# A change to a kernel

A Trainium2 kernel in raw Bass. Each change is traced through the code before it is run; then its result is given, and at the end why.

## The inputs

From the reference program:

~~~python
kernel_name = 'mk_decoder_preln_d2_seqx_r8_7bdd04'
~~~

The reference program's inputs, by name, type and shape:

~~~text
x: float32 [2, 512, 128]
ctx_1024: float32 [2, 154, 128]
L0_attn_w_qkv: float32 [3072, 128]
L0_attn_w_out: float32 [128, 1024]
L0_xattn_Wq: float32 [128, 128]
L0_xattn_bq: float32 [128]
L0_xattn_Wk: float32 [128, 128]
L0_xattn_bk: float32 [128]
L0_xattn_Wv: float32 [128, 128]
L0_xattn_bv: float32 [128]
L0_xattn_Wo: float32 [128, 128]
L0_xattn_bo: float32 [128]
L0_ffn_w_gate: float32 [352, 128]
L0_ffn_w_up: float32 [352, 128]
L0_ffn_w_down: float32 [128, 352]
L1_attn_Wq: float32 [6, 128, 128]
L1_attn_bq: float32 [6, 128]
L1_attn_Wk: float32 [6, 128, 128]
L1_attn_bk: float32 [6, 128]
L1_attn_Wv: float32 [6, 128, 128]
L1_attn_bv: float32 [6, 128]
L1_attn_Wo: float32 [6, 128, 128]
L1_attn_bo: float32 [6, 128]
L1_attn_omega: float32 [6, 8, 8]
L1_attn_g1: float32 [6, 128]
L1_attn_be1: float32 [6, 128]
L1_attn_W1: float32 [6, 128, 512]
L1_attn_bf1: float32 [6, 512]
L1_attn_W2: float32 [6, 512, 128]
L1_attn_bf2: float32 [6, 128]
L1_attn_g2: float32 [6, 128]
L1_attn_be2: float32 [6, 128]
L1_xattn_Wq: float32 [128, 128]
L1_xattn_bq: float32 [128]
L1_xattn_Wk: float32 [128, 128]
L1_xattn_bk: float32 [128]
L1_xattn_Wv: float32 [128, 128]
L1_xattn_bv: float32 [128]
L1_xattn_Wo: float32 [128, 128]
L1_xattn_bo: float32 [128]
L1_ffn_Wqkv: float32 [6, 128, 3072]
L1_ffn_q_scale: float32 [6, 64]
L1_ffn_k_scale: float32 [6, 64]
L1_ffn_Wo: float32 [6, 1024, 128]
L1_ffn_ln_g: float32 [6, 128]
L1_ffn_ln_b: float32 [6, 128]
L1_ffn_W1: float32 [6, 128, 682]
L1_ffn_b1: float32 [6, 682]
L1_ffn_W2: float32 [6, 341, 128]
L1_ffn_b2: float32 [6, 128]
~~~

## The kernel

This version passes the check below. Parts that the changes do not touch are left out, as marked.

~~~python
import math
from contextlib import ExitStack, contextmanager
import concourse.bass as bass
from concourse import mybir
F32 = mybir.dt.float32
BF16 = mybir.dt.bfloat16
ALU = mybir.AluOpType
ACT = mybir.ActivationFunctionType
AX = mybir.AxisListType.X
B, T, C = 2, 512, 128
N = B * T
NT = T // 128
S = 154
SH = S // 2
H, D = 16, 64
NP = H // 2
WIN = 32
INNER = H * D
# ... lines 19 to 21 left out
HS, DS = 16, 8
# ... lines 23 to 26 left out
NEG = -1e30
STAGE = 6
LAST = 'ABCDEF'[STAGE - 1]
class Signal:
    every = []
    def __init__(self, book, name, sem):
        self.book = book.setdefault(name, {"key": {}, "per": {}})
        self.sem, self.name, self.n = sem, name, 0
        self.loop = None
        Signal.every.append(self)
    def mark(self, key=None):
        self.n += 1
        if key is not None:
            self.book["key"][key] = (Loop.now, self.n)
        return self.sem, 1
    def value(self, loop, n):
        if loop is None:
            return n
        per = self.book["per"].get(loop, 0)
        if Loop.now == loop:
            return Loop.reg * per + n if per else n
        return n + (LAYERS - 1) * per
    def at(self, key):
        loop, n = self.book["key"].get(key, (None, 1))
        return self.sem, self.value(loop, n)
# ... lines 52 to 54 left out
def layers(eng, name, trips=LAYERS):
    before = {s: s.n for s in Signal.every}
    with eng.Fori(0, trips) as reg:
# ... lines 58 to 60 left out
        if s.n != n:
            s.book["per"][name] = s.n - n
            s.n = n + trips * (s.n - n)
# ... lines 64 to 69 stand in the diff
        def sg(name):
            return Signal(book, name, c.enter_context(nc.semaphore(name)))
        def raw(name):
            return c.enter_context(nc.semaphore(name))
        ps = c.enter_context(nc.psum_tensor("ps", [128, 8, 512], F32))
        x = sb("x", [128, N])
# ... lines 76 to 82 stand in the diff
        sq = sb("sq", [128, B, T])
        rs = sb("rs", [128, B, T])
        xn = sb("xn", [128, B, T])
        big = sb("big", [128, 38000])
# ... lines 87 to 100 left out
        full = [sg(f"full{k}") for k in range(8)]
        free = [sg(f"free{k}") for k in range(8)]
        taken = [Signal(book, f"taken{k}", None) for k in range(8)]
        dve_step, act_step, pool_step = sg("dve_step"), sg("act_step"), sg("pool_step")
        const_in, stored = raw("const_in"), raw("stored")
        centred, squared, rooted, normed = sg("centred"), sg("squared"), sg("rooted"), sg("normed")
        x_new = sg("x_new")
        S_ = {}
        def take(pe, *banks):
            for k in banks:
                t = taken[k]
                per = t.book["per"].get(Loop.now, 0) if Loop.now else 0
                v = (Loop.reg * per + t.n) if per else t.n
                if t.n > 0:
                    pe.wait_ge(free[k].sem, v)
                t.mark()
# ... lines 117 to 122 stand in the diff
            if center:
                take(pe, bank)
                pe.matmul(ps[:, bank, :], mean_m[:, :], src, start=True, stop=True).then_inc(*full[bank].mark((key, b, "mean")))
            pe.wait_ge(*squared.at((key, b)))
            take(pe, bank)
            pe.matmul(ps[:, bank, :], mean_m[:, :], sq[:, b, :], start=True, stop=True).then_inc(*full[bank].mark((key, b, "var")))
        def norm_dve(dve, key, b, bank, src, center=True, out_=None):
            if center:
                dve.wait_ge(*full[bank].at((key, b, "mean")))
                dve.tensor_tensor(xc[:, b, :], src, ps[:, bank, :], ALU.subtract).then_inc(*centred.mark((key, b)))
                dve.wait_ge(*centred.at((key, b)))
            dve.wait_ge(*rooted.at((key, b)))
            dve.tensor_tensor(xn[:, b, :] if out_ is None else out_, xc[:, b, :] if center else src, rs[:, b, :],
                              ALU.mult).then_inc(*normed.mark((key, b)))
        def norm_act(act, key, b, bank, src, eps, center=True, wait=()):
            if center:
                act.wait_ge(*centred.at((key, b)))
                act.sem_inc(free[bank].mark()[0], 1)
                act.activation(sq[:, b, :], xc[:, b, :], ACT.Square).then_inc(*squared.mark((key, b)))
            else:
                for w in wait:
                    act.wait_ge(*w)
                act.activation(sq[:, b, :], src, ACT.Square).then_inc(*squared.mark((key, b)))
            act.wait_ge(*full[bank].at((key, b, "var")))
            step(act, act_step, act.activation(rs[:, b, :], ps[:, bank, :], ACT.Ln, bias=eps5[:, eps:eps + 1]))
            act.sem_inc(free[bank].mark()[0], 1)
            act.activation(rs[:, b, :], rs[:, b, :], ACT.Exp, scale=-0.5).then_inc(*rooted.mark((key, b)))
        ar = Area()
        Wqkv = ar(5, INNER)
        Wo = ar(NP, C)
        QT = ar(NP, T)
        KT = ar(NP, T)
        V = ar(NT, INNER)
# ... lines 156 to 169 stand in the diff
        b1 = ar(6)
# ... lines 171 to 250 stand in the diff
                    last = pe.matmul(ps[:, 6, :], Wo[:, p, :], OT[:, p, :], start=p == 0, stop=p == NP - 1)
# ... lines 252 to 404 stand in the diff
            else:
                pe.wait_ge(*shifted.at(("F1", b)))
        cols = lambda b: slice(T * b, T * b + T)
        fix = sb("fix", [128, 3100])
        fat = [0]
        def keep(*dims):
# ... lines 411 to 413 left out
            assert fat[0] <= 3100, fat[0]
# ... lines 415 to 437 left out
        PE_ = a2(HS, S)
# ... lines 439 to 452 left out
        qb = a2(3, 88)
        eg = a2(2, I0)
        q_ready, k_ready, vv_ready = sg("q_ready"), sg("k_ready"), sg("vv_ready")
# ... lines 456 to 464 stand in the diff
            pe.matmul(ps[:, 0, :], w[:, 0, :], xn[:, b, :], start=True, stop=True).then_inc(*full[0].mark((key, b, "q")))
            take(pe, 1)
            pe.matmul(ps[:, 1, 0:S], w[:, 1, :], ctxT[:, b, :], start=True, stop=True).then_inc(*full[1].mark((key, b, "k")))
            take(pe, 2)
            for hf in range(2):
                last = pe.matmul(ps[0:SH, 2, 128 * hf:128 * hf + 128], ctxT[:, b, SH * hf:SH * hf + SH], w[:, 2, :],
                                 start=True, stop=True)
            last.then_inc(*full[2].mark((key, b, "v")))
        def qkv_act(act, key, b, bias):
            act.wait_ge(*full[0].at((key, b, "q")))
            act.activation(qt, ps[:, 0, :], ACT.Identity, bias=bias[:, 0:1]).then_inc(*q_ready.mark((key, b)))
            read(act, 0, q_ready, (key, b))
            act.wait_ge(*full[1].at((key, b, "k")))
            act.activation(kt, ps[:, 1, 0:S], ACT.Identity, bias=bias[:, 1:2]).then_inc(*k_ready.mark((key, b)))
            read(act, 1, k_ready, (key, b))
            act.wait_ge(*full[2].at((key, b, "v")))
            src = ps[0:SH, 2, 0:256].rearrange("p (a c) -> p a c", a=2)
            if key == "B":
                ins = act.activation(vt[0:SH, :, :], src, ACT.Copy)
            else:
                src = ps[0:SH, 2, 0:256].rearrange("p (a d) -> p a d", d=DS)
                ins = act.activation(vt1.rearrange("p a (h d) -> p (a h) d", d=9)[0:SH, :, 0:DS], src, ACT.Copy)
            ins.then_inc(*vv_ready.mark((key, b)))
            read(act, 2, vv_ready, (key, b))
        def out_pe(pe, key, b, w, src, wait):
            pe.wait_ge(*wait)
            take(pe, 3)
            pe.matmul(ps[:, 3, :], w, src, start=True, stop=True).then_inc(*full[3].mark((key, b, "y")))
        def out_dve(dve, key, b, bias, bank=3):
            dve.wait_ge(*full[bank].at((key, b, "y")))
            dve.scalar_tensor_tensor(x[:, cols(b)], ps[:, bank, :], bias, x[:, cols(b)], ALU.add, ALU.add)\
                .then_inc(*x_new.mark((key, b)))
            read(dve, bank, x_new, (key, b))
        def b_pe(pe):
            for b in range(B):
                norm_pe(pe, "B1", b, b, x[:, cols(b)], wait=(x_new.at(("A", b)),))
# ... lines 501 to 527 left out
        def b_act(act):
            for b in range(B):
                norm_act(act, "B1", b, b, None, 0)
            for b in range(B):
                qkv_act(act, "B", b, Bb)
                for t in range(NT + 1):
# ... lines 534 to 537 left out
                    if t > 0:
# ... lines 539 to 541 left out
                        act.activation(pt2[0:SH, u % 2, 0:256], ps[0:SH, k, 0:256], ACT.Copy).then_inc(*b_turn.mark((b, u)))
                        read(act, k, b_turn, (b, u))
                act.wait_ge(*full[2].at(("B", b, "o")))
                act.activation(ctxo, ps[:, 2, :], ACT.Identity, bias=Bb[:, 2:3]).then_inc(*b_ctx.mark(("B", b)))
                read(act, 2, b_ctx, ("B", b))
        def b_dve(dve):
            for b in range(B):
                norm_dve(dve, "B1", b, b, x[:, cols(b)])
            for b in range(B):
                for t in range(NT + 1):
                    if t < NT:
# ... lines 553 to 558 left out
                        for r in range(TOPK // 8):
                            src = sc_[:, i, :] if r == 0 else rem[:, i, :]
# ... lines 561 to 747 left out
        def e_act(act):
            for b in range(B):
                norm_act(act, "E1", b, b, None, 0)
            for b in range(B):
                qkv_act(act, "E", b, Eb)
                for t in range(NT):
                    for h in range(HS):
# ... lines 755 to 758 left out
                        ins = act.activation(PE_[:, h, :], ps[:, k, S * j:S * j + S], ACT.Exp, bias=mx[:, 1, h:h + 1], scale=DS ** -0.5)
# ... lines 760 to 833 left out
        def d_pe_layer(pe, L):
            pe.wait_ge(d_loaded, L * (16 * 7) + 16 * 7)
            pe.wait_ge(*d_om.at("om"))
            for b in range(B):
# ... lines 838 to 855 left out
                for ch in range(3):
                    take(pe, ch)
                    sl = slice(128 * ch, 128 * ch + 128)
# ... lines 859 to 869 left out
                for ch in range(NT):
                    sl = slice(128 * ch, 128 * ch + 128)
# ... lines 872 to 972 left out
        def d_dve_layer(dve, L):
# ... lines 974 to 977 left out
            for b in range(B):
                dve.wait_ge(*d_om.at("om"))
                dve.sem_inc(d_in.mark(b)[0], 1)
                for ch in range(3):
                    k = 3 + ch
                    dve.wait_ge(*full[k].at(("D", b, "st", ch)))
                    ins = dve.tensor_tensor(st[:, ch, :], ps[:, k, 0:144], own, ALU.mult)
                    if ch > 0:
                        step(dve, dve_step, ins)
                        ins = dve.tensor_tensor(st[:, ch, :], st[:, ch - 1, :], st[:, ch, :], ALU.add)
# ... lines 988 to 1029 left out
                dve.tensor_tensor(x[:, cols(b)], x[:, cols(b)], o[:, cols(b)], ALU.add).then_inc(*x_new.mark(("D", b)))
# ... lines 1031 to 1049 left out
        def f_pe_layer(pe, L):
# ... lines 1051 to 1055 left out
            for b in range(B):
                pe.wait_ge(*affine.at(("F", b)))
                for i, (c0, m) in enumerate(DIC):
                    for j in range(2):
                        k = 2 * i + j
                        take(pe, k)
                        pe.matmul(ps[0:m, k, :], W1[:, DI * j + c0:DI * j + c0 + m], xn[:, b, :], start=True, stop=True)\
                            .then_inc(*full[k].mark(("F", b, "f", k)))
# ... lines 1064 to 1067 left out
                last.then_inc(*full[6].mark(("F", b, "f2")))
        def f_pe(pe):
            for b in range(B):
                norm_pe(pe, "F0", b, b, x[:, cols(b)], wait=(x_new.at(("E", b)),))
# ... lines 1072 to 1074 left out
        def f_act_layer(act, L):
# ... lines 1076 to 1078 left out
            for b in range(B):
                act.wait_ge(*normed.at(("F1", b)))
                act.activation(xn[:, b, :], xn[:, b, :], ACT.Identity, bias=lng[:, 1:2], scale=lng[:, 0:1]).then_inc(*affine.mark(("F", b)))
            for b in range(B):
                for i, (c0, m) in enumerate(DIC):
                    k = 2 * i + 1
                    act.wait_ge(*full[k].at(("F", b, "f", k)))
                    if b == 1:
                        act.wait_ge(*f_mul.at((0, i)))
                    act.activation(fg[0:m, i, :], ps[0:m, k, :], ACT.Gelu, bias=b1[0:m, 3 + i:4 + i]).then_inc(*gg.mark((b, i)))
# ... lines 1089 to 1101 left out
        def f_dve_layer(dve, L):
            dve.wait_ge(fa_loaded, L * 48 + 48)
            for j in range(4):
                ins = dve.tensor_scalar(tab[:, j, :], tab0[:, j, :], scl[:, j:j + 1], None, ALU.mult)
# ... lines 1106 to 1109 left out
            for b in range(B):
                dve.wait_ge(*x_new.at(("F", b)))
# ... lines 1112 to 1116 left out
            for b in range(B):
                for i, (c0, m) in enumerate(DIC):
                    k = 2 * i
                    dve.wait_ge(*full[k].at(("F", b, "f", k)))
                    dve.wait_ge(*gg.at((b, i)))
                    if b == 1:
                        dve.wait_ge(*full[6].at(("F", 0, "f2")))
# ... lines 1124 to 1126 left out
                dve.wait_ge(*full[6].at(("F", b, "f2")))
                dve.scalar_tensor_tensor(x[:, cols(b)], ps[:, 6, :], lng[:, 2:3], x[:, cols(b)], ALU.add, ALU.add).then_inc(*x_new.mark(("Ff", b)))
                read(dve, 6, x_new, ("Ff", b))
            dve.sem_inc(f_used.mark("layer")[0], 1)
        def f_dve(dve):
            step(dve, dve_step, dve.memset(xsh[:, :, :], 0.0))
            step(dve, dve_step, dve.memset(P, 0.0))
            for b in range(B):
                norm_dve(dve, "F0", b, b, x[:, cols(b)])
                dve.tensor_copy(aside[:, b, :], x[:, cols(b)]).then_inc(*x_new.mark(("aside", b)))
                dve.wait_ge(*x_new.at(("aside", b)))
                dve.wait_ge(*normed.at(("F0", b)))
                dve.tensor_copy(x[:, cols(b)], xn[:, b, :]).then_inc(*x_new.mark(("F0", b)))
                dve.wait_ge(*x_new.at(("F0", b)))
            dve.wait_ge(f_const, 48)
            with layers(dve, "F") as L:
                f_dve_layer(dve, L)
            for b in range(B):
                dve.wait_ge(*x_new.at(("Ff", b)))
# ... lines 1146 to 1152 stand in the diff
        def ff_weights(sp, l):
            for dst, name in ((W1, "F_w1"), (W2.rearrange("p a b -> p (a b)"), "F_w2"), (b1, "F_b1"), (lng[:, 0:2], "F_ln"), (lng[:, 2:3], "F_b2")):
                sp.dma_start(dst, A[name][bass.ds(l * 128, 128), :]).then_inc(ff_loaded, 16)
        def f_sp(sp):
            sp.wait_ge(*x_new.at(("E", 1)))
            for dst, name in ((tab0, "tabF"), (seg, "seg"), (spread, "spread")):
                sp.dma_start(dst, A[name]).then_inc(f_const, 16)
            fa_weights(sp, 0)
            ff_weights(sp, 0)
            with layers(sp, "F", LAYERS - 1) as L:
                sp.wait_ge(*x_new.at(("F", 1)))
# ... lines 1164 to 1167 left out
        def load(eng, dst, src, sem):
            eng.dma_start(dst, src).then_inc(sem, 16)
        n_const = 18 * 16
        @block.sync
        def _(sp):
# ... lines 1173 to 1182 left out
            sp.wait_ge(*x_new.at((LAST if STAGE < 6 else "F_end", 1)))
# ... lines 1184 to 1186 left out
        def _(pe):
# ... lines 1188 to 1204 left out
        def _(act):
# ... lines 1206 to 1224 left out
        def _(dve):
# ... lines 1226 to 1231 left out
            attn_dve(dve, "A", False)
# ... lines 1233 to 1238 left out
            if STAGE >= 5:
                e_dve(dve)
            if STAGE >= 6:
# ... lines 1242 to 1248 stand in the diff
def swapped(w):
    w = w.reshape(*w.shape[:-1], H, 2, D // 2)
    return w[..., ::-1, :].reshape(*w.shape[:-3], INNER)
# ... lines 1252 to 1255 left out
def more(a, f, np):
# ... lines 1257 to 1263 left out
    for j, n in enumerate(("gate", "up")):
        for ch in range(3):
            part = f("L0_ffn_w_" + n)[128 * ch:128 * ch + 128]
# ... lines 1267 to 1289 left out
    a["F_wo"] = rows(g("Wo").reshape(L, NP, 128, C).transpose(0, 2, 1, 3).reshape(L, 128, NP * C))
    sw = lambda v: np.concatenate([v[:, D // 2:], v[:, :D // 2]], 1)
# ... lines 1292 to 1294 left out
    def parts(v):
        z = np.zeros((L, 3 * 128, v.shape[2]), np.float32)
        z[:, :DI] = v
        return z.reshape(L, 3, 128, -1).transpose(0, 2, 1, 3)
    a["F_w2"] = rows(parts(g("W2")).reshape(L, 128, 3 * C))
# ... lines 1300 to 1311 stand in the diff
    import concourse.bacc as bacc
    from concourse.bass_utils import run_bass_kernel_spmd as run
    f = lambda name: np.asarray(inp[name])
    a = {}
    a["x"] = f("x").reshape(N, C).T
    a["mean_m"] = np.full((128, 128), 1 / 128, np.float32)
    a["ident"] = np.eye(128, dtype=np.float32)
# ... lines 1319 to 1325 stand in the diff
    a["eps5"] = e
    half = np.arange(0, D, 2, dtype=np.float32)
    freqs = np.arange(T, dtype=np.float32)[:, None] * (1.0 / 10000.0 ** (half / D)).astype(np.float32)[None, :]
    cos, sin = np.cos(freqs).T, np.sin(freqs).T
    cos2 = np.concatenate([cos] * 4, 0)
    sin2 = np.concatenate([-sin, sin] * 2, 0)
    a["tab0"] = np.stack([cos2, sin2, cos2, sin2], 1).astype(np.float32)
    base = (half + 0.4 * D) / (1.4 * D)
    power = (np.arange(T, dtype=np.float32) - T // 2) / (WIN // 2)
    sc = (base[:, None] ** power[None, :]).astype(np.float32)
    sc = np.concatenate([sc] * 4, 0)
# ... lines 1337 to 1342 left out
    for turn in range(2):
        nc = bacc.Bacc("TRN2", target_bir_lowering=False, num_devices=1)
        A = {k: nc.dram_tensor(f"in_{k}", v.shape, mybir.dt.from_np(v.dtype), kind="ExternalInput").ap() for k, v in a.items()}
# ... lines 1346 to 1349 left out
~~~

## The check

Each version is built for the chip and then run in the instruction-level simulator with its race detector on. The run must end, and the outputs must be finite and agree with the reference within bounds. A version can fail by a data race, a semaphore race, a deadlock, NaN or inf, wrong values, a read of memory that it has not written, or a refusal by the build. The simulator fills memory that was never written with NaN and refuses most reads of bytes that still belong to an earlier tile.

## Change 1, to the kernel above

~~~diff
--- before.py
+++ after.py
@@ -64,6 +64,7 @@
     Loop.now = None
 def build(nc, A, out, book, stage=99):
     Signal.every = []
+    nc.disable_value_cache = True
     with ExitStack() as c:
         def sb(name, shape, dt=F32):
             return c.enter_context(nc.sbuf_tensor(name, shape, dt))
@@ -76,7 +77,7 @@
         mean_m = sb("mean_m", [128, 128])
         ident = sb("ident", [128, 128])
         identb = sb("identb", [128, 128], BF16)
-        band = sb("band", [128, 160], BF16)
+        band = sb("band", [128, 480], BF16)
         ones = sb("ones", [1, 128])
         eps5 = sb("eps5", [128, 4])
         xc = sb("xc", [128, B, T])
@@ -117,6 +118,9 @@
         def step(eng, sgn, ins, extra=None):
             ins.then_inc(*sgn.mark(("step", sgn.n)))
             eng.wait_ge(*sgn.at(("step", sgn.n - 1)))
+        def read(eng, bank, sgn, key):
+            eng.wait_ge(*sgn.at(key))
+            eng.sem_inc(free[bank].mark()[0], 1)
         def norm_pe(pe, key, b, bank, src, wait=(), center=True):
             for w in wait:
                 pe.wait_ge(*w)
@@ -156,14 +160,15 @@
         OT = ar(NP, T)
         tab0 = ar(4, T)
         tab = ar(4, T)
-        P = ar(2, 2, 256)
-        PT = ar(2, 2, 256)
+        P = ar(3, 4, 256)
+        PT = ar(2, 4, 128)
+        PTb = ar(2, 4, 32)
+        knr = ar(2, T)
         tmp = ar(4, T)
         sqh = ar(4, T)
-        rk = ar(T)
         rq = ar(NT, H)
-        seg = ar(NP, H)
-        spread = ar(NP, 128)
+        seg = ar(2)
+        spread = ar(128)
         scl = ar(4)
         W1 = ar(2 * DI)
         W2 = ar(3, C)
@@ -171,80 +176,89 @@
         fg = QT[:, 0:3, :]
         fh = QT[:, 3:6, :]
         lng = ar(3)
-        nm = sb("nm", [128, 2, 8])
+        nm = sb("nm", [128, 3, 16])
         QKV = ("q", "r", "k", "s")
         wsel = {"q": 0, "k": 1, "v": 2, "r": 3, "s": 4}
         roped, raised, v_ready, k_sq, q_sq = sg("roped"), sg("raised"), sg("v_ready"), sg("k_sq"), sg("q_sq")
         part1, part2 = sg("part1"), sg("part2")
         k_norm, q_norm, k_raised = sg("k_norm"), sg("q_norm"), sg("k_raised")
+        guarded, turned_b = sg("guarded"), sg("turned_b")
         topped, exped, scaled, turned, merged = sg("topped"), sg("exped"), sg("scaled"), sg("turned"), sg("merged")
         tabs_ready, gated, shifted = sg("tabs_ready"), sg("gated"), sg("shifted")
         attn_loaded, ffn_loaded = raw("attn_loaded"), raw("ffn_loaded")
+        UNITS = 2 * NP
+        def unit(u):
+            return u // 2, 2 * (u % 2), 2 * (u % 2)
         def attn_pe(pe, key, src, l2):
             for b in range(B):
                 src_ready(pe, key, b)
-                for p in range(NP):
-                    for j, w in enumerate(QKV):
-                        take(pe, j)
-                        pe.matmul(ps[:, j, :], Wqkv[:, wsel[w], 128 * p:128 * p + 128], src(b), start=True, stop=True)\
-                            .then_inc(*full[j].mark((key, b, p)))
+                for p in range(NP + 1):
+                    if p < NP:
+                        for j, w in enumerate(QKV):
+                            take(pe, j)
+                            pe.matmul(ps[:, j, :], Wqkv[:, wsel[w], 128 * p:128 * p + 128], src(b), start=True, stop=True)\
+                                .then_inc(*full[j].mark((key, b, p)))
+                        t, hf = p // 2, p % 2
+                        take(pe, 4)
+                        pe.matmul(ps[:, 4, :], src(b)[:, 128 * t:128 * t + 128], Wqkv[:, 2, 512 * hf:512 * hf + 512],
+                                  start=True, stop=True).then_inc(*full[4].mark((key, b, "v", p)))
                     if l2 and p > 0:
                         l2_pe(pe, key, b, p - 1)
-                if l2:
-                    l2_pe(pe, key, b, NP - 1)
-                for t in range(NT):
-                    for hf in range(2):
-                        take(pe, 4 + hf)
-                        pe.matmul(ps[:, 4 + hf, :], src(b)[:, 128 * t:128 * t + 128], Wqkv[:, 2, 512 * hf:512 * hf + 512],
-                                  start=True, stop=True).then_inc(*full[4 + hf].mark((key, b, "v", t)))
-                if l2:
-                    pe.wait_ge(*k_norm.at((key, b)))
-                    for p in range(NP):
-                        k = p % 4
-                        take(pe, k)
-                        pe.matmul(ps[:, k, :], spread[0:16, p, :], rk[0:16, :], start=True, stop=True)\
-                            .then_inc(*full[k].mark((key, b, "kn", p)))
-                units = [(p, t) for p in range(NP) for t in range(NT)]
-                for u in range(len(units) + 2):
-                    if u < len(units):
-                        p, t = units[u]
-                        sl = 2 * (u % 2)
-                        k0 = WIN if t == 0 else 0
-                        pe.wait_ge(*(k_raised if l2 else roped).at((key, b, p) if l2 else (key, b, p, "k")))
+                for u in range(UNITS + 3):
+                    if u < UNITS:
+                        p, t0, sl = unit(u)
                         pe.wait_ge(*roped.at((key, b, p, "q")))
+                        pe.wait_ge(*(k_raised.at((key, b, p)) if l2 else roped.at((key, b, p, "k"))))
                         take(pe, sl, sl + 1)
                         for h in range(2):
-                            pe.matmul(ps[:, sl + h, k0:160], identb[:, :], band[:, k0:160], start=True, stop=False)
-                            last = pe.matmul(ps[:, sl + h, k0:160], QT[64 * h:64 * h + 64, p, 128 * t:128 * t + 128],
-                                             KT[64 * h:64 * h + 64, p, 128 * t - WIN + k0:128 * t + 128],
-                                             start=False, stop=True)
-                            last.then_inc(*full[sl + h].mark((key, b, p, t)))
-                    if 1 <= u <= len(units):
-                        p, t = units[u - 1]
-                        pb, tb = (u - 1) % 2, 4 + (u - 1) % 2
-                        pe.wait_ge(*scaled.at((key, b, p, t)))
+                            m0 = 0 if t0 == 0 else 160
+                            pe.matmul(ps[:, sl + h, 0:320], identb[:, :], band[:, m0:m0 + 320], start=True, stop=False)
+                        for i in range(2):
+                            t = t0 + i
+                            k0 = WIN if t == 0 else 0
+                            for h in range(2):
+                                last = pe.matmul(ps[:, sl + h, 160 * i + k0:160 * i + 160],
+                                                 QT[64 * h:64 * h + 64, p, 128 * t:128 * t + 128],
+                                                 KT[64 * h:64 * h + 64, p, 128 * t - WIN + k0:128 * t + 128],
+                                                 start=False, stop=i == 1)
+                                if i == 1:
+                                    last.then_inc(*full[sl + h].mark((key, b, u)))
+                    if 0 <= u - 2 < UNITS:
+                        w = u - 2
+                        p, t0, _ = unit(w)
+                        tb = 4 + w % 2
+                        pe.wait_ge(*scaled.at((key, b, w)))
                         take(pe, tb)
-                        for h in range(2):
+                        for j in range(4):
+                            last = pe.transpose(ps[:, tb, 128 * j:128 * j + 128], P[:, w % 3, j, 96 + WIN:256], ident[:, :])
+                        last.then_inc(*full[tb].mark((key, b, w)))
+                        take(pe, 6)
+                        for j in range(4):
+                            if t0 + j % 2 > 0:
+                                last = pe.transpose(ps[:, 6, 32 * j:32 * j + 32], P[0:32, w % 3, j, 0:128], ident[0:32, 0:32])
+                        last.then_inc(*full[6].mark((key, b, w)))
+                    if u >= 3:
+                        w = u - 3
+                        p, t0, _ = unit(w)
+                        pe.wait_ge(*turned.at((key, b, w)))
+                        if w == 0:
+                            pe.wait_ge(*v_ready.at((key, b, NP - 1)))
+                        if t0 == 0:
+                            take(pe, 7)
+                        for j in range(4):
+                            h, t = j // 2, t0 + j % 2
+                            f = 128 * p + 64 * h
+                            last = pe.matmul(ps[64 * h:64 * h + 64, 7, 128 * t:128 * t + 128], V[:, t, f:f + 64],
+                                             PT[:, w % 2, j, :], start=True, stop=t == 0)
+                        pe.wait_ge(*turned_b.at((key, b, w)))
+                        for j in range(4):
+                            h, t = j // 2, t0 + j % 2
+                            f = 128 * p + 64 * h
                             if t > 0:
-                                pe.transpose(ps[:, tb, 256 * h:256 * h + 128], P[:, pb, h, 0:128], ident[:, :])
-                            last = pe.transpose(ps[:, tb, 256 * h + 128:256 * h + 256], P[:, pb, h, 128:256], ident[:, :])
-                        last.then_inc(*full[tb].mark((key, b, p, t)))
-                    if u >= 2:
-                        p, t = units[u - 2]
-                        pb, ob = u % 2, 6 + p % 2
-                        pe.wait_ge(*turned.at((key, b, p, t)))
-                        if t == 0:
-                            take(pe, ob)
-                            if p == 0:
-                                pe.wait_ge(*v_ready.at((key, b, NT - 1)))
-                        for h in range(2):
-                            o = ps[64 * h:64 * h + 64, ob, 128 * t:128 * t + 128]
-                            f = 128 * p + 64 * h
-                            last = pe.matmul(o, V[:, t, f:f + 64], PT[:, pb, h, 128:256], start=True, stop=t == 0)
-                            if t > 0:
-                                last = pe.matmul(o, V[96:128, t - 1, f:f + 64], PT[96:128, pb, h, 0:128],
-                                                 start=False, stop=True, tile_position=(96, 64 * h))
-                        last.then_inc(*full[ob].mark((key, b, p, t)))
+                                last = pe.matmul(ps[64 * h:64 * h + 64, 7, 128 * t:128 * t + 32], V[96:128, t - 1, f:f + 64],
+                                                 PTb[96:128, w % 2, j, :], start=False, stop=True, tile_position=(96, 64 * h),
+                                                 skip_group_check=True)
+                        last.then_inc(*full[7].mark((key, b, w)))
                 take(pe, 6)
                 for p in range(NP):
                     pe.wait_ge(*merged.at((key, b, p)))
@@ -252,153 +266,148 @@
                 last.then_inc(*full[6].mark((key, b, "y")))
         def l2_pe(pe, key, b, p):
             pe.wait_ge(*k_sq.at((key, b, p)))
+            take(pe, 5)
+            pe.matmul(ps[:, 5, :], spread[:, :], sqh[:, 2 + p % 2, :], start=True, stop=True).then_inc(*full[5].mark((key, b, "ssk", p)))
+            pe.wait_ge(*q_sq.at((key, b, p)))
             if p == 0:
-                take(pe, 6, 7)
-            m = pe.matmul(ps[0:16, 6, :], seg[:, p, :], sqh[:, 2 + p % 2, :], start=p == 0, stop=p == NP - 1)
-            pe.wait_ge(*q_sq.at((key, b, p)))
+                take(pe, 7)
             for t in range(NT):
                 last = pe.matmul(ps[:, 7, 16 * t + 2 * p:16 * t + 2 * p + 2], sqh[:, p % 2, 128 * t:128 * t + 128],
-                                 seg[:, 0, 0:2], start=True, stop=True)
+                                 seg[:, 0:2], start=True, stop=True)
             last.then_inc(*full[7].mark((key, b, "ssq", p)))
-            if p == NP - 1:
-                pass
         def attn_act(act, key, l2):
             for b in range(B):
-                for p in range(NP):
-                    if l2:
-                        if p >= 2:
-                            act.wait_ge(*full[7].at((key, b, "ssq", p - 2)))
-                        act.wait_ge(*full[0].at((key, b, p)))
-                        act.activation(sqh[:, p % 2, :], ps[:, 0, :], ACT.Square).then_inc(*q_sq.mark((key, b, p)))
-                        act.wait_ge(*full[2].at((key, b, p)))
-                        act.activation(sqh[:, 2 + p % 2, :], ps[:, 2, :], ACT.Square).then_inc(*k_sq.mark((key, b, p)))
-                for t in range(NT):
-                    for hf in range(2):
-                        act.wait_ge(*full[4 + hf].at((key, b, "v", t)))
-                        act.activation(V[:, t, 512 * hf:512 * hf + 512], ps[:, 4 + hf, :], ACT.Copy)\
-                            .then_inc(*(free[4].mark() if hf == 0 else v_ready.mark((key, b, t))))
-                    act.wait_ge(*v_ready.at((key, b, t)))
-                    act.sem_inc(free[5].mark()[0], 1)
+                for p in range(NP + 1):
+                    if p < NP:
+                        if l2:
+                            if p >= 2:
+                                act.wait_ge(*full[7].at((key, b, "ssq", p - 2)))
+                            act.wait_ge(*full[0].at((key, b, p)))
+                            act.activation(sqh[:, p % 2, :], ps[:, 0, :], ACT.Square).then_inc(*q_sq.mark((key, b, p)))
+                            act.wait_ge(*full[2].at((key, b, p)))
+                            act.activation(sqh[:, 2 + p % 2, :], ps[:, 2, :], ACT.Square).then_inc(*k_sq.mark((key, b, p)))
+                        t, hf = p // 2, p % 2
+                        act.wait_ge(*full[4].at((key, b, "v", p)))
+                        act.activation(V[:, t, 512 * hf:512 * hf + 512], ps[:, 4, :], ACT.Copy).then_inc(*v_ready.mark((key, b, p)))
+                        read(act, 4, v_ready, (key, b, p))
+                    if l2 and p > 0:
+                        w = p - 1
+                        kn = knr[:, w % 2, :]
+                        act.wait_ge(*guarded.at((key, b, w)))
+                        step(act, act_step, act.activation(kn, kn, ACT.Ln, scale=2.0 ** 20))
+                        act.activation(kn, kn, ACT.Exp, scale=-0.5, bias=eps5[:, 3:4]).then_inc(*k_norm.mark((key, b, w)))
                 if l2:
-                    act.wait_ge(*part1.at((key, b, "guard")))
-                    step(act, act_step, act.activation(rk[0:16, :], rk[0:16, :], ACT.Ln, scale=2.0 ** 20))
-                    act.activation(rk[0:16, :], rk[0:16, :], ACT.Exp, scale=-0.5, bias=eps5[0:16, 3:4])\
-                        .then_inc(*k_norm.mark((key, b)))
+                    act.wait_ge(*guarded.at((key, b, "q")))
                     step(act, act_step, act.activation(rq, rq, ACT.Ln, scale=2.0 ** 20))
                     act.activation(rq, rq, ACT.Exp, scale=-0.5, bias=eps5[:, 3:4]).then_inc(*q_norm.mark((key, b)))
-                units = [(p, t) for p in range(NP) for t in range(NT)]
-                for u in range(len(units) + 1):
-                    if u < len(units):
-                        p, t = units[u]
-                        sl, pb = 2 * (u % 2), u % 2
-                        k0 = WIN if t == 0 else 0
-                        act.wait_ge(*topped.at((key, b, p, t)))
-                        for h in range(2):
-                            sc = rq8[:, t, 2 * p + h:2 * p + h + 1] if l2 else D ** -0.5
-                            ins = act.activation(P[:, pb, h, 96 + k0:256], ps[:, sl + h, k0:160], ACT.Exp,
-                                                 bias=nm[:, u % 2, 2 + h:3 + h], scale=sc,
-                                                 accum_out=nm[:, u % 2, 4 + h:5 + h])
-                            if h == 0:
+                for u in range(UNITS + 2):
+                    if u < UNITS:
+                        p, t0, sl = unit(u)
+                        act.wait_ge(*topped.at((key, b, u)))
+                        for j in range(4):
+                            h, i = j // 2, j % 2
+                            sc = rq8[:, t0 + i, 2 * p + h:2 * p + h + 1] if l2 else D ** -0.5
+                            ins = act.activation(P[:, u % 3, j, 96:256], ps[:, sl + h, 160 * i:160 * i + 160], ACT.Exp,
+                                                 bias=nm[:, u % 3, 4 + j:5 + j], scale=sc, accum_out=nm[:, u % 3, 8 + j:9 + j])
+                            if j == 1:
                                 ins.then_inc(*free[sl].mark())
-                            else:
-                                ins.then_inc(*exped.mark((key, b, p, t)))
-                        act.wait_ge(*exped.at((key, b, p, t)))
-                        act.sem_inc(free[sl + 1].mark()[0], 1)
-                    if u >= 1:
-                        p, t = units[u - 1]
-                        tb, pb = 4 + (u - 1) % 2, (u - 1) % 2
-                        act.wait_ge(*full[tb].at((key, b, p, t)))
-                        src_ = ps[:, tb, :].rearrange("p (h k) -> p h k", h=2)
-                        if t == 0:
-                            ins = act.activation(PT[:, pb, :, 128:256], src_[:, :, 128:256], ACT.Copy)
-                        else:
-                            step(act, act_step, act.activation(PT[96:128, pb, :, 0:128], src_[96:128, :, 0:128], ACT.Copy))
-                            ins = act.activation(PT[:, pb, :, 128:256], src_[:, :, 128:256], ACT.Copy)
-                        ins.then_inc(*turned.mark((key, b, p, t)))
-                        act.wait_ge(*turned.at((key, b, p, t)))
-                        act.sem_inc(free[tb].mark()[0], 1)
+                        ins.then_inc(*exped.mark((key, b, u)))
+                        read(act, sl + 1, exped, (key, b, u))
+                    if u >= 2:
+                        w = u - 2
+                        tb = 4 + w % 2
+                        act.wait_ge(*full[tb].at((key, b, w)))
+                        act.activation(PT[:, w % 2, :, :], ps[:, tb, :].rearrange("p (j k) -> p j k", j=4), ACT.Copy)\
+                            .then_inc(*turned.mark((key, b, w)))
+                        read(act, tb, turned, (key, b, w))
         rq8 = sb("rq8", [128, NT, H])
         def attn_dve(dve, key, l2):
             for b in range(B):
-                for p in range(NP):
-                    for j, w in enumerate(QKV):
-                        if l2 and w == "q":
-                            dve.wait_ge(*q_sq.at((key, b, p)))
-                        elif l2 and w == "k":
-                            dve.wait_ge(*k_sq.at((key, b, p)))
-                        else:
-                            dve.wait_ge(*full[j].at((key, b, p)))
-                        if (b, p) != (0, 0):
-                            pp = (b, p - 1) if p else (b - 1, NP - 1)
-                            dve.wait_ge(*roped.at((key, *pp, "q" if j < 2 else "k")))
-                        dve.tensor_tensor(tmp[:, j, :], ps[:, j, :], (tab if l2 else tab0)[:, j, :], ALU.mult)\
-                            .then_inc(*(part1 if j < 2 else part2).mark((key, b, p, j)))
-                        dve.wait_ge(*(part1 if j < 2 else part2).at((key, b, p, j)))
-                        dve.sem_inc(free[j].mark()[0], 1)
+                for p in range(NP + 1):
+                    if p < NP:
+                        for j, w in enumerate(QKV):
+                            if l2 and w == "q":
+                                dve.wait_ge(*q_sq.at((key, b, p)))
+                            elif l2 and w == "k":
+                                dve.wait_ge(*k_sq.at((key, b, p)))
+                            else:
+                                dve.wait_ge(*full[j].at((key, b, p)))
+                            if (b, p) != (0, 0):
+                                pp = (b, p - 1) if p else (b - 1, NP - 1)
+                                dve.wait_ge(*roped.at((key, *pp, "q" if j < 2 else "k")))
+                            part = part1 if j < 2 else part2
+                            dve.tensor_tensor(tmp[:, j, :], ps[:, j, :], (tab if l2 else tab0)[:, j, :], ALU.mult)\
+                                .then_inc(*part.mark((key, b, p, j)))
+                            read(dve, j, part, (key, b, p, j))
+                    if l2 and p > 0:
+                        w = p - 1
+                        dve.wait_ge(*full[5].at((key, b, "ssk", w)))
+                        if w >= 2:
+                            dve.wait_ge(*k_raised.at((key, b, w - 2)))
+                        elif b > 0:
+                            dve.wait_ge(*k_raised.at((key, b - 1, NP - 2 + w)))
+                        dve.tensor_scalar(knr[:, w % 2, :], ps[:, 5, :], 1e-24, None, ALU.max).then_inc(*guarded.mark((key, b, w)))
+                        read(dve, 5, guarded, (key, b, w))
                 if l2:
                     dve.wait_ge(*full[7].at((key, b, "ssq", NP - 1)))
-                    step(dve, dve_step, dve.tensor_scalar(rk[0:16, :], ps[0:16, 6, :], 1e-24, None, ALU.max))
-                    dve.sem_inc(free[6].mark()[0], 1)
                     dve.tensor_scalar(rq, ps[:, 7, 0:64].rearrange("p (t h) -> p t h", t=NT), 1e-24, None, ALU.max)\
-                        .then_inc(*part1.mark((key, b, "guard")))
-                    dve.wait_ge(*part1.at((key, b, "guard")))
-                    dve.sem_inc(free[7].mark()[0], 1)
-                    for p in range(NP):
-                        k = p % 4
-                        dve.wait_ge(*full[k].at((key, b, "kn", p)))
-                        dve.wait_ge(*roped.at((key, b, p, "k")))
-                        dve.tensor_tensor(KT[:, p, :], KT[:, p, :], ps[:, k, :], ALU.mult)\
-                            .then_inc(*k_raised.mark((key, b, p)))
-                        dve.wait_ge(*k_raised.at((key, b, p)))
-                        dve.sem_inc(free[k].mark()[0], 1)
+                        .then_inc(*guarded.mark((key, b, "q")))
+                    read(dve, 7, guarded, (key, b, "q"))
                     dve.wait_ge(*q_norm.at((key, b)))
                     step(dve, dve_step, dve.tensor_scalar(rq8[:, :, :], rq, 8.0, None, ALU.mult))
-                units = [(p, t) for p in range(NP) for t in range(NT)]
-                for u in range(len(units) + 1):
-                    if u < len(units):
-                        p, t = units[u]
-                        sl, i = 2 * (u % 2), u % 2
-                        k0 = WIN if t == 0 else 0
-                        dve.wait_ge(*full[sl].at((key, b, p, t)))
-                        dve.wait_ge(*full[sl + 1].at((key, b, p, t)))
-                        if u >= 2:
-                            dve.wait_ge(*exped.at((key, b, *units[u - 2])))
-                        step(dve, dve_step, dve.tensor_reduce(nm[:, i, 0:2], ps[:, sl:sl + 2, k0:160], AX, ALU.max))
+                for u in range(UNITS + 4):
+                    if u < UNITS:
+                        p, t0, sl = unit(u)
+                        i = u % 3
+                        dve.wait_ge(*full[sl].at((key, b, u)))
+                        dve.wait_ge(*full[sl + 1].at((key, b, u)))
+                        step(dve, dve_step, dve.tensor_reduce(nm[:, i, 0:4], ps[:, sl:sl + 2, 0:320].rearrange("p h (i k) -> p h i k", i=2),
+                                                              AX, ALU.max))
                         if l2:
-                            step(dve, dve_step, dve.tensor_tensor(nm[:, i, 0:2], nm[:, i, 0:2], rq8[:, t, 2 * p:2 * p + 2], ALU.mult))
-                        dve.tensor_scalar(nm[:, i, 2:4], nm[:, i, 0:2], -1.0 if l2 else -D ** -0.5, None, ALU.mult)\
-                            .then_inc(*topped.mark((key, b, p, t)))
-                    if u >= 1:
-                        p, t = units[u - 1]
-                        i = (u - 1) % 2
-                        k0 = WIN if t == 0 else 0
-                        dve.wait_ge(*exped.at((key, b, p, t)))
-                        step(dve, dve_step, dve.reciprocal(nm[:, i, 6:8], nm[:, i, 4:6]))
-                        for h in range(2):
-                            ins = dve.tensor_scalar(P[:, i, h, 96 + k0:256], P[:, i, h, 96 + k0:256],
-                                                    nm[:, i, 6 + h:7 + h], None, ALU.mult)
-                        ins.then_inc(*scaled.mark((key, b, p, t)))
-                        if t == 1 and p > 0:
-                            merge_dve(dve, key, b, p - 1)
-                merge_dve(dve, key, b, NP - 1)
+                            step(dve, dve_step, dve.tensor_tensor(
+                                nm[:, i, 0:4].rearrange("p (h i) -> p h i", h=2), nm[:, i, 0:4].rearrange("p (h i) -> p h i", h=2),
+                                rq8[:, t0:t0 + 2, 2 * p:2 * p + 2].rearrange("p i h -> p h i"), ALU.mult))
+                        dve.tensor_scalar(nm[:, i, 4:8], nm[:, i, 0:4], -1.0 if l2 else -D ** -0.5, None, ALU.mult)\
+                            .then_inc(*topped.mark((key, b, u)))
+                    if 1 <= u <= UNITS:
+                        w = u - 1
+                        i = w % 3
+                        dve.wait_ge(*exped.at((key, b, w)))
+                        step(dve, dve_step, dve.reciprocal(nm[:, i, 12:16], nm[:, i, 8:12]))
+                        dve.tensor_tensor(P[:, i, :, 96:256], P[:, i, :, 96:256],
+                                          nm[:, i, 12:16].unsqueeze(2).to_broadcast([128, 4, 160]), ALU.mult)\
+                            .then_inc(*scaled.mark((key, b, w)))
+                    if 2 <= u < UNITS + 2:
+                        w = u - 2
+                        j0 = 1 if w % 2 == 0 else 0
+                        v = lambda a: a.rearrange("p (h i k) -> p h i k", h=2, i=2)[96:128, :, j0:2, :]
+                        dve.wait_ge(*full[6].at((key, b, w)))
+                        dve.tensor_copy(v(PTb[:, w % 2, :, :].rearrange("p j k -> p (j k)")), v(ps[:, 6, 0:128]))\
+                            .then_inc(*turned_b.mark((key, b, w)))
+                        read(dve, 6, turned_b, (key, b, w))
+                    if u >= 4 and (u - 4) % 2 == 1:
+                        merge_dve(dve, key, b, (u - 4) // 2)
                 dve.wait_ge(*full[6].at((key, b, "y")))
                 dve.tensor_tensor(x[:, T * b:T * b + T], x[:, T * b:T * b + T], ps[:, 6, :], ALU.add)\
                     .then_inc(*x_new.mark((key, b)))
-                dve.wait_ge(*x_new.at((key, b)))
-                dve.sem_inc(free[6].mark()[0], 1)
+                read(dve, 6, x_new, (key, b))
         def merge_dve(dve, key, b, p):
-            ob = 6 + p % 2
-            dve.wait_ge(*full[ob].at((key, b, p, NT - 1)))
-            dve.tensor_copy(OT[:, p, :], ps[:, ob, :]).then_inc(*merged.mark((key, b, p)))
-            dve.wait_ge(*merged.at((key, b, p)))
-            dve.sem_inc(free[ob].mark()[0], 1)
-        def attn_pool(pool, key):
-            for b in range(B):
-                for p in range(NP):
-                    pool.wait_ge(*part1.at((key, b, p, 1)))
-                    pool.tensor_tensor(QT[:, p, :], tmp[:, 0, :], tmp[:, 1, :], ALU.add).then_inc(*roped.mark((key, b, p, "q")))
-                    pool.wait_ge(*part2.at((key, b, p, 3)))
-                    pool.tensor_tensor(KT[:, p, :], tmp[:, 2, :], tmp[:, 3, :], ALU.add).then_inc(*roped.mark((key, b, p, "k")))
+            dve.wait_ge(*full[7].at((key, b, 2 * p + 1)))
+            dve.tensor_copy(OT[:, p, :], ps[:, 7, :]).then_inc(*merged.mark((key, b, p)))
+            read(dve, 7, merged, (key, b, p))
+        def attn_pool(pool, key, l2):
+            for b in range(B):
+                for p in range(NP + 1):
+                    if p < NP:
+                        pool.wait_ge(*part1.at((key, b, p, 1)))
+                        pool.tensor_tensor(QT[:, p, :], tmp[:, 0, :], tmp[:, 1, :], ALU.add).then_inc(*roped.mark((key, b, p, "q")))
+                        pool.wait_ge(*part2.at((key, b, p, 3)))
+                        pool.tensor_tensor(KT[:, p, :], tmp[:, 2, :], tmp[:, 3, :], ALU.add).then_inc(*roped.mark((key, b, p, "k")))
+                    if l2 and p > 0:
+                        w = p - 1
+                        pool.wait_ge(*roped.at((key, b, w, "k")))
+                        pool.wait_ge(*k_norm.at((key, b, w)))
+                        pool.tensor_tensor(KT[:, w, :], KT[:, w, :], knr[:, w % 2, :], ALU.mult).then_inc(*k_raised.mark((key, b, w)))
         def src_ready(pe, key, b):
             if key == "A":
                 pe.wait_ge(*normed.at(("A2", b)))
@@ -456,9 +465,6 @@
         picked, b_exp, b_prob, b_turn, b_ctx = sg("picked"), sg("b_exp"), sg("b_prob"), sg("b_turn"), sg("b_ctx")
         signed, q4, turned4, expg, hgate = sg("signed"), sg("q4"), sg("turned4"), sg("expg"), sg("hgate")
         kb_ready, e_max, e_exp, e_turn_a, e_turn_d, e_norm = sg("kb_ready"), sg("e_max"), sg("e_exp"), sg("e_turn_a"), sg("e_turn_d"), sg("e_norm")
-        def read(eng, bank, sgn, key):
-            eng.wait_ge(*sgn.at(key))
-            eng.sem_inc(free[bank].mark()[0], 1)
         def qkv_pe(pe, key, b, w):
             pe.wait_ge(*normed.at((key + "1", b)))
             take(pe, 0)
@@ -1146,7 +1152,7 @@
                 dve.tensor_tensor(x[:, cols(b)], x[:, cols(b)], aside[:, b, :], ALU.add).then_inc(*x_new.mark(("F_end", b)))
         def f_pool(pool):
             with layers(pool, "F") as L:
-                attn_pool(pool, "F")
+                attn_pool(pool, "F", True)
         def fa_weights(sp, l):
             for dst, name in ((Wqkv.rearrange("p a b -> p (a b)"), "F_w"), (scl, "F_scl"), (Wo.rearrange("p a b -> p (a b)"), "F_wo")):
                 sp.dma_start(dst, A[name][bass.ds(l * 128, 128), :]).then_inc(fa_loaded, 16)
@@ -1242,7 +1248,7 @@
                 f_dve(dve)
         @block.gpsimd
         def _(pool):
-            attn_pool(pool, "A")
+            attn_pool(pool, "A", False)
             if STAGE >= 6:
                 f_pool(pool)
         print([(taken[k].n, free[k].n) for k in range(8)])
@@ -1300,12 +1306,8 @@
     a["F_b1"] = rows(np.concatenate([parts(g("b1")[:, :DI, None])[..., 0], parts(g("b1")[:, DI:, None])[..., 0]], 2))
     a["F_ln"] = rows(np.stack([g("ln_g"), g("ln_b")], 2))
     a["F_b2"] = rows(g("b2")[:, :, None])
-    seg = np.zeros((128, NP, H), np.float32)
-    spread = np.zeros((128, NP, 128), np.float32)
-    for p in range(NP):
-        for j in range(2):
-            seg[64 * j:64 * j + 64, p, 2 * p + j] = 1
-            spread[2 * p + j, p, 64 * j:64 * j + 64] = 1
+    seg = (i[:, None] // D == np.arange(2)[None, :]).astype(np.float32)
+    spread = (i[:, None] // D == i[None, :] // D).astype(np.float32)
     a["seg"], a["spread"] = seg, spread
 def kernel(**inp):
     import numpy as np
@@ -1319,7 +1321,9 @@
     import ml_dtypes
     a["identb"] = np.eye(128).astype(ml_dtypes.bfloat16)
     q, k = np.arange(128)[:, None], np.arange(160)[None, :]
-    a["band"] = np.where((k >= q) & (k <= q + WIN), 0.0, NEG).astype(ml_dtypes.bfloat16)
+    see = (k >= q) & (k <= q + WIN)
+    see = np.concatenate([see & (k >= WIN), see, see], 1)
+    a["band"] = np.where(see, 0.0, NEG).astype(ml_dtypes.bfloat16)
     a["ones"] = np.ones((1, 128), np.float32)
     e = np.zeros((128, 4), np.float32)
     e[:] = [1e-5, 1e-6, math.log(0.25), 10 * math.log(2)]
~~~

### Trace

1. Hunks in order.
 - Value cache disabled.
 - `band` goes 160 to 480 columns.
 - `read` moves up.
 - The area gains `P` 3x4x256, `PT` 2x4x128, `PTb` and `knr`. It loses `rk`, and `seg`/`spread` shrink.
 - `nm` becomes 3x16.
 - Signals `guarded` and `turned_b` are added.
 - `attn_pe` has V projection through bank 4, score units of two query tiles in banks 0-3, large transposes in banks 4/5, 32-column transposes in bank 6, and outputs in bank 7.
 - `l2_pe` uses banks 5 and 7.
 - `attn_act`, `attn_dve`, `merge_dve` and `attn_pool` follow.
 - The local `read` is removed, the Pool calls gain `l2`, and the host arrays `seg`, `spread` and `band` change.

2. Space. Old minus new in floats: P +2048, PT 0, PTb +256, knr +1024, rk -512, seg -126, spread -896. That is +1794. Sum: Wqkv 5120, Wo 1024, QT/KT/V/OT 16384, tab0+tab 4096, P 3072, PT 1024, PTb 256, knr 1024, tmp+sqh 4096, rq 64, seg 2, spread 128, scl 4, W1 at most 768 (DI fits three chunks of 128), W2 384, b1 6, lng 3. Total is at most 37455, under 38000. `band` adds 640 bytes and `nm` 128, both small.

3. Projection loop. For p = 0..7, banks 0-3 are taken once and freed by `read(dve, j, part, ...)`. Bank 4 is taken once and freed by `read(act, 4, v_ready, ...)`. With t=p//2, hf=p%2 all eight V halves are written. In the l2 case DVE reads bank 0 only after `q_sq` and bank 2 only after `k_sq`, so ACT and DVE do not meet in a bank. Counts balance.

4. Does the K norm chain lock up? At p=1 PE issues QKV(1), V(1), ssk(0), ssq(0). DVE does products(1), then guards 0. ACT takes `guarded` 0 and gives `k_norm` 0. Pool does roped(1), then waits `k_norm` 0. DVE products(2) need roped(1), already ahead of that wait. `knr` slot 0 is rewritten at w=2 after `k_raised` 0. For b=1, w=0 waits key NP-2=6 and w=1 waits 7, the right slots. `sqh` reuse is held by ssq p-2. The chain moves.

5. Bank 7 in l2: taken at p=0 and freed by the "q" guard after ssq 7. Its small matmuls all start and accumulate nothing, so bit clearing is harmless. Bank 5: one take per p, one `guarded` read each.

6. Score units. u=0: p=0, t0=0, banks 0/1. The band matmul writes columns 0:320 with `start=True`; tile 0 adds on 32:160, tile 1 on 160:320, both `start=False`. Bits for all 320 columns were set by the one start, so both add. Columns 0:32 hold the mask, so the 160-wide max and Exp read written data. u=1 uses band 160:480 and banks 2/3. The last, u=15, is p=7, t0=2. Since one start serves both tiles, nothing clears here.

7. Slots of three. ACT writes P[u%3] after `topped` u, which follows score matmul u. PE issued that after the transposes of unit u-3, and matmuls start and complete in program order. `nm` slot u-3 was released by `exped`, awaited by DVE earlier. PT[w%2] is written after transposes w, which follow the outputs of w-2. PTb is ordered the same way through `full[6]`.

8. Bank 6 and the tail. For w=0 only j=1 and 3 are transposed, and DVE copies `j0:2` with j0=1, the same two. For w=1 all four. DVE `read` frees bank 6 each unit, and the closing `take(pe, 6)` plus `read(dve, 6, x_new...)` balance. Merges occur at u=5,7,...,19, so p=0..7. PE at u=5 takes bank 7 for w=2, needing merge 0. DVE reaches that merge after scores 5 and transposes 3, both ahead of the take on PE. No cycle.

9. Is the query slice of 32 enough? A query q sees k from q to q+32, and previous-tile keys are k<32, so only q<32 matters. P columns 96:128 land on partitions 96:128 of bank 6. V[96:128, t-1] matches those keys.

10. Do the late additions into bank 7 still add? The removed code started a 128-column block and at once added the previous-tile part. The new first loop runs `last = pe.matmul(ps[64 * h:64 * h + 64, 7, 128 * t:128 * t + 128], ..., start=True, stop=t == 0)` for all four j. Then `pe.wait_ge(*turned_b.at((key, b, w)))`, and then the additions with `start=False`.
 The Trainium skill's PSUM page states that a start matmul clears the written bits of the whole 2 KiB bank on the quadrants it writes, and a later non-start matmul overwrites where a bit is clear.
 - w=0, h=0 (partitions 0-63): j=0 starts columns 0:128; j=1 starts 128:256, clearing the bits of 0:128 and setting its own. The addition is only for t=1, columns 128:160, whose bits are set. Correct.
 - w=1, h=0: j=0 starts t=2, setting 256:384. j=1 starts t=3 and clears all bits in bank 7 on those quadrants, leaving only 384:512 set. The addition for t=2 targets 256:288 with clear bits, so it overwrites. The addition for t=3 on 384:416 is correct.
 - h=1 repeats this on partitions 64-127 with j=2 and 3. Its quadrants differ from h=0, so neither half restores the other's bits.

11. Does anything restore those bits? Between the two loops stands only the semaphore wait. `skip_group_check=True` silences a group check and does not alter bits. ACT and DVE writes cannot set bits either. So every odd unit, w=15 included, loses the own-tile product for queries 256..287, in both heads.

12. Consequence. `merge_dve` copies bank 7 into OT, and Wo projects it into x. For those 32 tokens per batch only the previous-tile share of attention remains; query 287 keeps one previous key of 33. The data stay finite. This happens in stage A and in every F layer, and later stages read x.

13. Remaining places. The score group closes with a stop covering only 160:320; the Trainium skill does not say how a checker treats that, and it gives no visible refusal. `i` used for `seg` in `more` is defined, if at all, in omitted lines, so it is not judged. The broadcast operand on DVE and the partition-96 copy respect engine access. `tile_position=(96, 64 * h)` matches its operands.

14. Weighing. Waits, counts, slots and space close. The bank-wide clearing by t=3's start before t=2's addition holds on every schedule, being PE program order. The forecast is finite but wrong output.

Verdict before the run: it gives wrong values (chance of passing: 14 in 100).

### Result

The version deadlocked.

~~~text
DeadlockException: Deadlock detected!
simulate(): machine quiescent with 54 timeline(s) still parked — deadlock:
  core 0 I-10600: parked on SemWait { wait: SyncWait { sync_type: semaphore, id: 100, ant_name: Some("full0"), wait_mode: sem_ge_imm, wait_value: Some(12), wait_reg: None }, receive_overhead_ns: 7 }
  core 0 I-16634: parked on SemWait { wait: SyncWait { sync_type: semaphore, id: 131, ant_name: Some("part1"), wait_mode: sem_ge_imm, wait_value: Some(2), wait_reg: None }, receive_overhead_ns: 35 }
[cut]
~~~

## Trying a fix

The cut message names no engine: one waiter wants `full0` at 12, another `part1` at 2. `attn_pool` first waits for `part1` at 2, DVE's second product. The projection marks `full[j]` under `(key, b, p)`; the changed score line marks `full[sl + h]` under `(key, b, u)`, the same tuples. The later mark replaces the recorded count. Three norm marks (likely, calls unprinted) and eight projections make 11, so score unit 0 is 12. DVE's first product awaits it, keeps bank 0, and PE stalls at its next take. Banks 1 to 3 collide likewise; no other printed signal does. The score mark and both DVE waits need a tuple of their own. Steps 10 and 11 separately found bank 7's cleared bits; each addition must directly follow its own start.

~~~diff
--- before.py
+++ after.py
@@ -223,5 +223,5 @@
                                                  start=False, stop=i == 1)
                                 if i == 1:
-                                    last.then_inc(*full[sl + h].mark((key, b, u)))
+                                    last.then_inc(*full[sl + h].mark((key, b, "score", u)))
                     if 0 <= u - 2 < UNITS:
                         w = u - 2
@@ -246,13 +246,10 @@
                         if t0 == 0:
                             take(pe, 7)
+                        pe.wait_ge(*turned_b.at((key, b, w)))
                         for j in range(4):
                             h, t = j // 2, t0 + j % 2
                             f = 128 * p + 64 * h
                             last = pe.matmul(ps[64 * h:64 * h + 64, 7, 128 * t:128 * t + 128], V[:, t, f:f + 64],
-                                             PT[:, w % 2, j, :], start=True, stop=t == 0)
-                        pe.wait_ge(*turned_b.at((key, b, w)))
-                        for j in range(4):
-                            h, t = j // 2, t0 + j % 2
-                            f = 128 * p + 64 * h
+                                             PT[:, w % 2, j, :], start=True, stop=True)
                             if t > 0:
                                 last = pe.matmul(ps[64 * h:64 * h + 64, 7, 128 * t:128 * t + 32], V[96:128, t - 1, f:f + 64],
@@ -360,6 +357,6 @@
                         p, t0, sl = unit(u)
                         i = u % 3
-                        dve.wait_ge(*full[sl].at((key, b, u)))
-                        dve.wait_ge(*full[sl + 1].at((key, b, u)))
+                        dve.wait_ge(*full[sl].at((key, b, "score", u)))
+                        dve.wait_ge(*full[sl + 1].at((key, b, "score", u)))
                         step(dve, dve_step, dve.tensor_reduce(nm[:, i, 0:4], ps[:, sl:sl + 2, 0:320].rearrange("p h (i k) -> p h i k", i=2),
                                                               AX, ALU.max))
~~~

Projection and score waits now resolve to different counts, so DVE's first product can run. No take, free or space total changes. The `turned_b` wait moves ahead of four matmuls that none of its producers needs, so it adds no cycle. Each bank 7 addition finds the bits its own start just set. The remaining risk is in left-out lines, the score group's partial stop, and races that the deadlock hid. These weigh less than the two faults closed. Chance of passing: 77 in 100.

The patched version passed the check.

The pass confirms that the hang is gone, in the simulator only, since the patched version was not run on a chip. The new key cures the collision. No run tested the bank 7 hunk alone. "must directly follow its own start" is too strong: each addition has only to precede the next start on its quadrants. The early `turned_b` wait gives up own-tile matmuls overlapping DVE's copy. `Signal.mark` still accepts repeated keys. Three norm marks was a guess at left-out lines.

## Why change 1 failed

The deciding rule is in the kernel's own code: `mark` stores `self.book["key"][key]`, so equal keys on one signal leave only the last count, and every wait on that key takes it. Before the change the score key `(key, b, p, t)` had four parts and protected the projection's three-part key. A chip would hang too, since the impossible wait values are in the program.

For bank 7 the rule is the bank-wide clearing of step 10, from the Trainium skill's PSUM page. The removed loop kept it by issuing each addition before the next start.

The trace in hindsight. Step 4 went wrong: "The chain moves" assumed that each `at` returns its own projection's count. Step 3's "Counts balance" holds for takes and frees, but it left the values of the waits on `full` unchecked. Step 14's "Waits, counts, slots and space close" is false for the waits. Step 2 labels its differences "Old minus new", but they are new minus old; its totals hold. Step 6 passed the score mark without comparing its key to the projection's. Writing out the keys of `full[0]` shows (A, 0, 0) used twice.

Steps 10 to 12 name a second fault, which the failing run stopped too early to show and which no run tested alone. It stands, because t=3's start clears the bits before t=2's addition. The patched version lacks it, since each addition there comes before the next start. That fault would come later than the hang, so wrong values were not the first failure.

To carry over. When a change adds or renames keys of marks on a shared signal, list every key marked on each semaphore and check that none repeats where a wait needs the count of an earlier mark, because here the last mark silently sets the value of every wait on that key.
